# A change to a kernel

A Trainium2 kernel in Tile for eight cores. Each change is traced through the code before it is run; then its result is given, and at the end why.

## The inputs

From the reference program:

~~~python
kernel_name = 'mk_seq_preln_d1_jaxref_r8_d16aee'
_drawn_inputs = setup_float32
def setup_float32(seed: int=0):
    np.random.seed(seed)
    _w = jnp.asarray
    def _L0_attn_setup():
        import jax, jax.numpy as jnp
        import numpy as np
        LN_EPS = 1e-05
        def _phi(x):
            return jax.nn.elu(x) + 1.0
        key = jax.random.key(0)
        ks = jax.random.split(key, 5)
        B, N, D = (4, 1024, 128)
        s = 1.0 / np.sqrt(D)
        return {'H': jax.random.normal(ks[0], (B, N, D), dtype=jnp.float32), 'W_qkv': jax.random.normal(ks[1], (3 * D, D), dtype=jnp.float32) * s, 'b_qkv': jax.random.normal(ks[2], (3 * D,), dtype=jnp.float32) * 0.01, 'W_proj': jax.random.normal(ks[3], (D, D), dtype=jnp.float32) * s, 'b_proj': jax.random.normal(ks[4], (D,), dtype=jnp.float32) * 0.01, 'gamma': jnp.ones((D,), dtype=jnp.float32), 'beta': jnp.zeros((D,), dtype=jnp.float32)}
    _L0_attn_in = _L0_attn_setup()
    def _L0_ffn_setup():
        import jax, jax.numpy as jnp
        import numpy as np
        D_MODEL = 128
        HIDDEN = 512
        N_EXPERTS = 8
        TOP_K = 2
        key = jax.random.key(0)
        k_x, k_r, k_w1, k_w2 = jax.random.split(key, 4)
        x = jax.random.normal(k_x, (2, 128, D_MODEL), dtype=jnp.float32)
        Wr = jax.random.normal(k_r, (D_MODEL, N_EXPERTS), dtype=jnp.float32) * 0.02
        W1 = jax.random.normal(k_w1, (N_EXPERTS, D_MODEL, HIDDEN), dtype=jnp.float32) * 0.02
        W2 = jax.random.normal(k_w2, (N_EXPERTS, HIDDEN, D_MODEL), dtype=jnp.float32) * 0.02
        return {'x': x, 'Wr': Wr, 'W1': W1, 'W2': W2}
    _L0_ffn_in = _L0_ffn_setup()
    _d = {'L0_attn_H': _L0_attn_in['H'], 'L0_attn_W_qkv': _L0_attn_in['W_qkv'], 'L0_attn_b_qkv': _L0_attn_in['b_qkv'], 'L0_attn_W_proj': _L0_attn_in['W_proj'], 'L0_attn_b_proj': _L0_attn_in['b_proj'], 'L0_attn_gamma': _L0_attn_in['gamma'], 'L0_attn_beta': _L0_attn_in['beta'], 'L0_ffn_Wr': _L0_ffn_in['Wr'], 'L0_ffn_W1': _L0_ffn_in['W1'], 'L0_ffn_W2': _L0_ffn_in['W2']}
    _x0 = _d['L0_attn_H']
    _d['L0_attn_H'] = jax.random.normal(jax.random.fold_in(jax.random.key(0), 1), (16, 256, 128), dtype=_x0.dtype)
    del _x0
    return _d
def setup_float32(seed=0):
    import zlib
    import numpy as np
    out = dict(_drawn_inputs(seed))
    spreads = {'L0_attn_gamma': (1.0, 0.2), 'L0_attn_beta': (0.0, 0.1)}
    factors = {'L0_ffn_Wr': 4.756, 'L0_ffn_W1': 4.547, 'L0_ffn_W2': 4.492}
    for name, (base, spread) in spreads.items():
        noise = np.random.default_rng([zlib.crc32(name.encode()), seed]).standard_normal(out[name].shape)
        drawn = base * np.exp(spread * noise) if base else spread * noise
        out[name] = jnp.asarray(drawn.astype(out[name].dtype))
    for name, factor in factors.items():
        out[name] = (out[name] * factor).astype(out[name].dtype)
    return out
def setup_inputs():
    return {k: jnp.asarray(v).astype(jnp.bfloat16) for k, v in setup_float32(0).items()}
~~~

## The kernel

This version passes the check below.

~~~python
import numpy as np
import ml_dtypes
import concourse.tile as tile
import concourse.bass as bass
from concourse import mybir
from concourse.libnrt import PhysicalAddress, get_dma_mask_from_physical, logical_to_physical_core_id
BF = mybir.dt.bfloat16
F32 = mybir.dt.float32
F16 = mybir.dt.float16
I32 = mybir.dt.int32
ALU = mybir.AluOpType
ACT = mybir.ActivationFunctionType
AX = mybir.AxisListType
ET = mybir.EngineType
GROUP = [list(range(8))]
NS = 960
BIG = 12582912.0
def input_shard_spec():
    return {"L0_attn_H": (("core_a", "core_b", "hbm"), None, None)}
def _consts():
    p = np.arange(128)
    ident = np.eye(128)
    cen = ident - 1.0 / 128
    ltri = p[:, None] < p[None, :]
    h_row = p // 8
    h_col = (p // 8 % 4) * 4 + p // 32
    m = h_row[:, None] == h_col[None]
    e = np.arange(8)
    ehx = np.tile(np.concatenate([np.tile(e / 2.0, 4), -0.25 * np.ones(8)])[None], (128, 1))
    cb = np.concatenate([ident, cen, m, ltri, ehx], 1).astype(ml_dtypes.bfloat16)
    sel = np.zeros((128, 2, 2, 128))
    for t2 in range(2):
        for q in range(128):
            sel[q, t2, q % 2, q // 64 * 64 + t2 * 32 + q % 64 // 2] = 1
    sel = sel.reshape(128, 512).astype(ml_dtypes.bfloat16)
    mha = (p // 8 % 4)[:, None] == np.arange(4)[None]
    slot = p[:, None] + 128 * np.arange(8)[None]
    k = np.arange(7)
    row = np.concatenate([
        64 + 64 * e,
        [0], np.full(8, -BIG - 1),
        (k[:, None] + 6 - e[None]).ravel(),
    ])
    cf = np.concatenate([mha, slot, np.tile(row[None], (128, 1))], 1).astype(np.float32)
    return cb, sel, cf
def kernel(tc, ins, outs):
    nc = tc.nc
    H, Wqkv, bqkv = ins["L0_attn_H"], ins["L0_attn_W_qkv"], ins["L0_attn_b_qkv"]
    Wp, bp = ins["L0_attn_W_proj"], ins["L0_attn_b_proj"]
    gamma, beta = ins["L0_attn_gamma"], ins["L0_attn_beta"]
    Wr, W1, W2 = ins["L0_ffn_Wr"], ins["L0_ffn_W1"], ins["L0_ffn_W2"]
    out = outs[0]
    V, S, G, PE = nc.vector, nc.scalar, nc.gpsimd, nc.tensor
    cb_np, sel_np, cf_np = _consts()
    cbd = nc.inline_tensor(cb_np, name="cbd")
    seld = nc.inline_tensor(sel_np, name="seld")
    cfd = nc.inline_tensor(cf_np, name="cfd")
    with (
        tc.sbuf_pool(name="sb", bufs=1) as sb,
        tc.manual_schedule(engines={ET.PE, ET.SP, ET.Activation, ET.DVE, ET.Pool}),
    ):
        def T(shape, dt, name):
            return sb.tile(shape, dt, name=name)
        S.preload_act_table_set("natural_log_exp_and_others")
        h_sb = T([128, 4, 128], BF, "h_sb")
        for b in range(2):
            nc.sync.dma_start(out=h_sb[b * 64:(b + 1) * 64], in_=H[b].rearrange("(t r) d -> r t d", t=4))
        cb = T([128, 552], BF, "cb")
        nc.sync.dma_start(out=cb[:], in_=cbd[:, :])
        wq_sb = T([128, 3, 128], BF, "wq_sb")
        nc.sync.dma_start(out=wq_sb[:], in_=Wqkv[:, :].rearrange("(s p) c -> p s c", p=128))
        wp_sb = T([128, 128], BF, "wp_sb")
        nc.sync.dma_start(out=wp_sb[:], in_=Wp[:, :])
        wr_sb = T([128, 8], BF, "wr_sb")
        nc.sync.dma_start(out=wr_sb[:], in_=Wr[:, :])
        ga_c = T([128, 1], BF, "ga_c")
        nc.sync.dma_start(out=ga_c[:], in_=gamma[:, None])
        cf = T([128, 85], F32, "cf")
        nc.sync.dma_start(out=cf[:], in_=cfd[:, :])
        be_b = T([128, 128], BF, "be_b")
        nc.sync.dma_start(out=be_b[:], in_=beta[None, :].to_broadcast([128, 128]))
        bp_c = T([128, 1], BF, "bp_c")
        nc.sync.dma_start(out=bp_c[:], in_=bp[:, None])
        be_c = T([128, 1], BF, "be_c")
        nc.sync.dma_start(out=be_c[:], in_=beta[:, None])
        wall = T([128, 2, 8, 512], BF, "wall")
        wo = T([128, 7, 2, 512], BF, "wo")
        sel = T([128, 2, 2, 128], BF, "sel")
        for e in range(8):
            nc.sync.dma_start(out=wall[:, 0, e], in_=W1[e])
        nc.sync.dma_start(out=sel[:], in_=seld[:, :].rearrange("p (a b c) -> p a b c", a=2, b=2))
        for e in range(8):
            nc.sync.dma_start(out=wall[:, 1, e].rearrange("p (c d) -> p c d", c=4), in_=W2[e].rearrange("(c p) d -> p c d", p=128))
        bqz = T([128, 384], BF, "bqz")
        V.memset(bqz[:], 0.0)
        zw = T([128, 512], BF, "zw")
        V.memset(zw[:], 0.0)
        V.memset(bqz[0:2, 0:256], 1.0)
        onesq = T([128, 128], BF, "onesq")
        V.memset(onesq[:], 1.0)
        ones16 = T([128, 128], F16, "ones16")
        V.memset(ones16[:], 1.0)
        vx = T([128, 4, 132], BF, "vx")
        V.memset(vx[:, :, 128:132], 1.0)
        lg = T([128, 4, 9], F32, "lg")
        V.memset(lg[:], -3e38)
        rst = T([128, 4, 9], F32, "rst")
        V.memset(rst[:], 0.0)
        V.memset(rst[:, :, 0:1], -3e38)
        eps = T([128, 1], F32, "eps")
        V.memset(eps[:], 1e-5)
        mone = T([128, 1], F32, "mone")
        V.memset(mone[:], -1.0)
        mo = T([128, 9], F32, "mo")
        V.memset(mo[:], 7.0)
        xg = T([128, 1024], BF, "xg")
        ysl = T([128, 8, 128], BF, "ysl")
        V.memset(ysl[64:128, 7], 0.0)
        every = [T([128, 8, 256], BF, f"every{a}") for a in range(2)]
        G.dma_start(out=bqz[0:1, 256:384].rearrange("o (hb ha v) -> o hb ha v", hb=4, ha=4),
                    in_=bqkv[256:384].rearrange("(ha hb v) -> hb ha v", hb=4, ha=4)[None])
        G.dma_start(out=bqz[0:1, 0:256], in_=bqkv[None, 0:256])
        ioi = T([128, NS], I32, "ioi")
        G.iota(ioi[:], pattern=[[1, NS]], base=0, channel_multiplier=0)
        iof = T([128, NS], F16, "iof")
        G.tensor_copy(iof[:], ioi[:])
        ident, cen, mask, ltri, ehx = cb[:, 0:128], cb[:, 128:256], cb[:, 256:384], cb[:, 384:512], cb[:, 512:552]
        mha, slot = cf[:, 0:4], cf[:, 4:12]
        thr8, soff, k56 = cf[:, 12:20], cf[:, 20:29], cf[:, 29:85].rearrange("p (k e) -> p k e", k=7)
        with tc.psum_pool(name="ps", bufs=1) as ps:
            def warm(n, cols=256):
                wm = ps.tile([128, 512], F32, name=f"wm{nc.next_id()}", tag="b1")
                for _ in range(n):
                    PE.matmul(wm[:, 0:cols], lhsT=zw[:, 0:128], rhs=zw[:, 0:cols], start=True, stop=True)
            warm(13)
            HT_ps = ps.tile([128, 512], BF, name="HT_ps", tag="b2")
            for t in range(4):
                PE.transpose(HT_ps[:, t * 128:(t + 1) * 128], h_sb[:, t], ident)
            wT_ps = ps.tile([128, 384], BF, name="wT_ps", tag="b0")
            for s in range(3):
                PE.transpose(wT_ps[:, s * 128:(s + 1) * 128], wq_sb[:, s], ident)
            k_ps = [ps.tile([128, 2, 128], F32, name=f"k_ps{i}", tag=f"b{6 + i}") for i in range(2)]
            for i in range(2):
                PE.matmul(k_ps[i][:], lhsT=onesq[:], rhs=bqz[:, 128:256].unsqueeze(1).to_broadcast([128, 2, 128]), start=True, stop=False)
            wc_ps = ps.tile([128, 8], F32, name="wc_ps", tag="b3")
            PE.matmul(wc_ps[:], lhsT=cen, rhs=wr_sb[:], start=True, stop=True)
            st1 = T([128, 4, 6], F32, "st1")
            mv1 = T([128, 4, 2], F32, "mv1")
            r1 = T([128, 4], F32, "r1")
            xn = T([128, 4, 128], BF, "xn")
            for i in range(2):
                sl = slice(2 * i, 2 * i + 2)
                for t in (2 * i, 2 * i + 1):
                    V.bn_stats(st1[:, t], h_sb[:, t])
                for t in (2 * i, 2 * i + 1):
                    V.bn_aggr(mv1[:, t], st1[:, t])
                S.activation(r1[:, sl], mv1[:, sl, 1], ACT.Ln, bias=eps[:])
                S.activation(r1[:, sl], r1[:, sl], ACT.Exp, scale=-0.5)
            HT = T([128, 512], BF, "HT")
            for t in range(4):
                V.tensor_scalar(xn[:, t], h_sb[:, t], mv1[:, t, 0:1], r1[:, t:t + 1], op0=ALU.subtract, op1=ALU.mult)
            wT = T([128, 384], BF, "wT")
            S.copy(wT[:, 0:256], wT_ps[:, 0:256])
            S.copy(
                wT[:, 256:384].rearrange("p (hb ha v) -> p ha hb v", hb=4, ha=4),
                wT_ps[:, 256:384].rearrange("p (ha hb v) -> p ha hb v", hb=4, ha=4),
            )
            wrc = T([128, 8], F32, "wrc")
            S.copy(wrc[:], wc_ps[:])
            wpz = T([128, 4, 128], BF, "wpz")
            wpv = wp_sb[:].rearrange("e (it ig i2 v) -> e it i2 ig v", it=2, ig=4, i2=2)
            for k in range(4):
                G.tensor_copy(wpz[:, k].rearrange("p (a b c) -> p a b c", a=4, b=4), wpv[:, k // 2, k % 2].unsqueeze(2).to_broadcast([128, 4, 4, 8]))
            gaf = T([128, 1], F32, "gaf")
            G.tensor_copy(gaf[:], ga_c[:])
            gm9 = T([128, 9], F32, "gm9")
            G.tensor_scalar(gm9[:, 8:9], gaf[:], 1.0 / 128, None, op0=ALU.mult)
            G.tensor_scalar(gm9[:, 0:8], wrc[:], gaf[:], None, op0=ALU.mult)
            gmb = T([128, 137], BF, "gmb")
            G.tensor_copy(gmb[:, 128:137], gm9[:])
            gml = T([128, 9], BF, "gml")
            G.tensor_tensor(gml[:], gm9[:], gmb[:, 128:137], op=ALU.subtract)
            wrh = T([128, 8], BF, "wrh")
            G.tensor_copy(wrh[:], wrc[:])
            wrl = T([128, 8], BF, "wrl")
            G.tensor_tensor(wrl[:], wrc[:], wrh[:], op=ALU.subtract)
            q1 = T([128, 4], F32, "q1")
            G.tensor_scalar(q1[:], r1[:], 1.0, None, op0=ALU.add)
            xT_ps = [ps.tile([128, 256], BF, name=f"xT_ps{i}", tag=f"b{5 - i}") for i in range(2)]
            xT = T([128, 512], BF, "xT")
            wz1_ps = ps.tile([128, 4, 128], F32, name="wz1_ps", tag="b0")
            wzb = T([128, 2, 4, 128], BF, "wzb")
            for t in range(2):
                PE.transpose(xT_ps[0][:, t * 128:(t + 1) * 128], xn[:, t], ident)
            S.copy(xT[:, 0:256], xT_ps[0][:])
            for k in range(4):
                PE.matmul(wz1_ps[:, k], lhsT=wpz[:, k], rhs=cen, start=True, stop=True)
            for t in range(2):
                PE.transpose(xT_ps[1][:, t * 128:(t + 1) * 128], xn[:, 2 + t], ident)
            V.tensor_copy(xT[:, 256:512], xT_ps[1][:])
            V.tensor_copy(HT[:], HT_ps[:])
            S.copy(wzb[:, 0], wz1_ps[:])
            V.tensor_scalar(gmb[:, 0:128], cen, gaf[:], None, op0=ALU.mult)
            ek = T([128, 4, 128], BF, "ek")
            kk = T([128, 4, 128], BF, "kk")
            v_ps = ps.tile([128, 4, 128], F32, name="v_ps", tag="b3")
            PE.matmul(v_ps[:], lhsT=onesq[:], rhs=bqz[:, 256:384].unsqueeze(1).to_broadcast([128, 4, 128]), start=True, stop=False)
            for t in range(4):
                PE.matmul(k_ps[t // 2][:, t % 2], lhsT=xT[:, t * 128:(t + 1) * 128], rhs=wT[:, 128:256], start=False, stop=t % 2 == 1)
            for t in range(4):
                PE.matmul(v_ps[:, t], lhsT=xT[:, t * 128:(t + 1) * 128], rhs=wT[:, 256:384], start=False, stop=t == 3)
            q_ps = ps.tile([128, 512], F32, name="q_ps", tag="b0")
            PE.matmul(q_ps[:], lhsT=bqz[:, 0:128], rhs=onesq[:].unsqueeze(1).to_broadcast([128, 4, 128]), start=True, stop=False)
            xv = xT[:].rearrange("p (t b r i) -> p b i t r", t=4, b=2, r=4)
            for b in range(2):
                PE.matmul(q_ps[:, b * 256:(b + 1) * 256], lhsT=wT[:, 0:128], rhs=xv[:, b], start=False, stop=b == 1)
            R_ps = ps.tile([128, 137], F32, name="R_ps", tag="b2")
            PE.matmul(R_ps[:], lhsT=cen, rhs=gmb[:], start=True, stop=False)
            PE.matmul(R_ps[:, 128:137], lhsT=cen, rhs=gml[:], start=False, stop=True)
            Rb = T([128, 137], BF, "Rb")
            Rl = T([128, 9], BF, "Rl")
            for i in range(2):
                sl = slice(2 * i, 2 * i + 2)
                S.activation(ek[:, sl], k_ps[i][:], ACT.Exp, bias=mone[:])
                V.scalar_tensor_tensor(kk[:, sl], k_ps[i][:], 1.0, ek[:, sl], op0=ALU.max, op1=ALU.min)
            eqq = T([128, 512], BF, "eqq")
            S.activation(eqq[:], q_ps[:], ACT.Exp, bias=mone[:])
            S.copy(vx[:, :, 0:128], v_ps[:])
            S.copy(Rb[:], R_ps[:])
            g_ps = [ps.tile([128, 132], F32, name=f"g_ps{b}", tag=f"b{5 - b}") for b in range(2)]
            k1_ps = [ps.tile([128, 1], F32, name=f"k1_ps{b}", tag=f"b{6 + b}") for b in range(2)]
            warm(2)
            for t in range(4):
                for b in range(2):
                    PE.matmul(k1_ps[b][:], lhsT=kk[b * 64:(b + 1) * 64, t], rhs=vx[b * 64:(b + 1) * 64, t, 128:129], start=t == 0, stop=t == 3)
            warm(4)
            bsum = T([128, 1], F32, "bsum")
            V.tensor_reduce(bsum[:], be_b[:], axis=AX.X, op=ALU.add)
            wz1 = T([128, 4, 4, 128], BF, "wz1")
            wz2 = T([128, 4, 4, 128], BF, "wz2")
            wz3 = T([128, 4, 2, 4, 9], BF, "wz3")
            def masked(eng, dst, src, ha):
                eng.tensor_scalar(dst[:, ha], src, mha[:, ha:ha + 1], None, op0=ALU.mult)
            masked(V, wz1, wzb[:, 0], 0)
            kden = T([128, 2, 128], BF, "kden")
            kvbd = T([128, 2, 128], BF, "kvbd")
            for b in range(2):
                V.tensor_scalar(kden[:, b], mask, k1_ps[b][:], None, op0=ALU.mult)
            qT = T([128, 512], BF, "qT")
            V.scalar_tensor_tensor(qT[:], q_ps[:], 1.0, eqq[:], op0=ALU.max, op1=ALU.min)
            for t in range(4):
                for b in range(2):
                    PE.matmul(g_ps[b][:, 0:128], lhsT=kk[b * 64:(b + 1) * 64, t], rhs=vx[b * 64:(b + 1) * 64, t, 0:128], start=t == 0, stop=t == 3)
            for b in range(2):
                V.tensor_tensor(kvbd[:, b], g_ps[b][:, 0:128], mask, op=ALU.mult)
            V.tensor_tensor(Rl[:], R_ps[:, 128:137], Rb[:, 128:137], op=ALU.subtract)
            D_ps = ps.tile([128, 2, 2, 2, 4, 16], F32, name="D_ps", tag="b6")
            U_ps = ps.tile([128, 2, 2, 2, 4, 16], F32, name="U_ps", tag="b7")
            qv = qT[:].rearrange("p (b it ig i2 j) -> p b ig it i2 j", b=2, it=2, ig=4, i2=2)
            def heads(dst, w_):
                for b in range(2):
                    for hb in range(4):
                        for ig in range(4):
                            PE.matmul(dst[ig * 32:ig * 32 + 32, :, :, b, hb, :], lhsT=w_[:, b, hb * 32:hb * 32 + 32], rhs=qv[:, b, ig],
                                      start=True, stop=True)
            heads(D_ps, kden)
            heads(U_ps, kvbd)
            mix = ps.tile([128, 76], F32, name="mix", tag="b1")
            wz3_ps, lb_ps = mix[:, 0:36].rearrange("p (k c) -> p k c", k=4), mix[:, 36:76].rearrange("p (k c) -> p k c", k=5)
            for k in range(4):
                PE.matmul(wz3_ps[:, k], lhsT=wpz[:, k], rhs=Rb[:, 128:137], start=True, stop=False)
                PE.matmul(wz3_ps[:, k], lhsT=wpz[:, k], rhs=Rl[:], start=False, stop=True)
            for t in range(4):
                for n, r in enumerate((wrh, wrl)):
                    PE.matmul(lb_ps[:, t], lhsT=HT[:, t * 128:(t + 1) * 128], rhs=r[:], start=n == 0, stop=n == 1)
            for n, r in enumerate((wrh, wrl)):
                PE.matmul(lb_ps[:, 4], lhsT=be_c[:].to_broadcast([128, 128]), rhs=r[:], start=n == 0, stop=n == 1)
            wz2_ps = ps.tile([128, 4, 128], F32, name="wz2_ps", tag="b2")
            for k in range(4):
                PE.matmul(wz2_ps[:, k], lhsT=wpz[:, k], rhs=Rb[:, 0:128], start=True, stop=True)
            rinv = T([128, 2, 256], F32, "rinv")
            oT = T([128, 4, 128], BF, "oT")
            Dh = D_ps[:].rearrange("p it i2 b hb j -> p it (i2 b hb j)")
            Uh = U_ps[:].rearrange("p it i2 b hb j -> p it (i2 b hb j)")
            for it in range(2):
                S.activation(rinv[:, it], Dh[:, it], ACT.Ln)
            for it in range(2):
                S.activation(rinv[:, it], rinv[:, it], ACT.Exp, scale=-1.0)
            S.copy(wzb[:, 1], wz2_ps[:])
            masked(V, wz1, wzb[:, 0], 1)
            masked(V, wz1, wzb[:, 0], 2)
            lgb = T([128, 4, 8], F32, "lgb")
            V.tensor_tensor(lgb[:], lb_ps[:, 0:4], q1[:].unsqueeze(2).to_broadcast([128, 4, 8]), op=ALU.mult)
            masked(V, wz1, wzb[:, 0], 3)
            V.tensor_tensor(lgb[:], lgb[:], lb_ps[:, 4].unsqueeze(1).to_broadcast([128, 4, 8]), op=ALU.add)
            wz3b = T([128, 2, 4, 9], BF, "wz3b")
            V.tensor_copy(wz3b[:, 0], wz3_ps)
            for it in range(2):
                V.scalar_tensor_tensor(oT[:, 2 * it:2 * it + 2].rearrange("p a b -> p (a b)"), rinv[:, it], 1e6, Uh[:, it], op0=ALU.min, op1=ALU.mult)
                if it == 0:
                    V.tensor_tensor(wz3b[:, 1], wz3_ps, wz3b[:, 0], op=ALU.subtract)
            for ha in range(4):
                masked(V, wz3, wz3b[:], ha)
            for ha in (2, 3):
                S.activation(wz2[:, ha], wzb[:, 1], ACT.Copy, scale=mha[:, ha:ha + 1])
            base = T([128, 4, 128], F32, "base")
            for t in range(4):
                G.tensor_scalar(base[:, t], h_sb[:, t], mv1[:, t, 0:1], q1[:, t:t + 1], op0=ALU.subtract, op1=ALU.mult)
            bmean = T([128, 1], F32, "bmean")
            G.tensor_scalar(bmean[:], bsum[:], 1.0 / 128, None, op0=ALU.mult)
            bcen = T([128, 128], F32, "bcen")
            G.tensor_scalar(bcen[:], be_b[:], bmean[:], None, op0=ALU.subtract)
            G.tensor_tensor(base[:], base[:], bcen[:].unsqueeze(1).to_broadcast([128, 4, 128]), op=ALU.add)
            mub = T([128, 4], F32, "mub")
            G.tensor_scalar(mub[:], mv1[:, :, 0], bmean[:], None, op0=ALU.add)
            P1 = [ps.tile([128, 2, 128], F32, name=f"P1{i}", tag=f"b{4 * i}") for i in range(2)]
            P3 = ps.tile([128, 4, 9], F32, name="P3", tag="b3")
            P2 = [ps.tile([128, 2, 128], F32, name=f"P2{i}", tag=f"b{(2, 5)[i]}") for i in range(2)]
            bpl = bp_c[:].to_broadcast([128, 128])
            for dst, r, n in ((P1[0], cen, 2), (P1[1], cen, 2), (P2[0], Rb[:, 0:128], 2), (P2[1], Rb[:, 0:128], 2)):
                PE.matmul(dst[:], lhsT=bpl, rhs=r.unsqueeze(1).to_broadcast([128, n, 128]), start=True, stop=False)
            for n, r in enumerate((Rb[:, 128:137], Rl[:])):
                PE.matmul(P3[:], lhsT=bpl, rhs=r.unsqueeze(1).to_broadcast([128, 4, 9]), start=n == 0, stop=False)
            for ks, hs in (((0, 1), (2, 3, 0, 1)), ((2, 3), (2, 3)), ((2, 3), (0, 1))):
                for k in ks:
                    for ha in hs:
                        PE.matmul(P1[ha // 2][:, ha % 2], lhsT=oT[:, k], rhs=wz1[:, ha, k], start=False, stop=k == 3 and ha % 2 == 1)
            for ha in (2, 3):
                for k in range(4):
                    PE.matmul(P2[1][:, ha % 2], lhsT=oT[:, k], rhs=wz2[:, ha, k], start=False, stop=k == 3 and ha % 2 == 1)
            for hl in range(2):
                for k in range(4):
                    for ha in range(4):
                        PE.matmul(P3[:, ha], lhsT=oT[:, k], rhs=wz3[:, ha, hl, k], start=False, stop=hl == 1 and k == 3 and ha == 3)
            ss2 = T([128, 4], F32, "ss2")
            st2 = T([128, 2, 6], F32, "st2")
            mv2 = T([128, 2, 2], F32, "mv2")
            junk = T([128, 4, 128], BF, "junk")
            for t in range(2):
                S.activation(junk[:, t], P1[0][:, t], ACT.Square, accum_out=ss2[:, t:t + 1])
            for t in range(2):
                V.bn_stats(st2[:, t], P1[1][:, t])
            for t in range(2):
                V.bn_aggr(mv2[:, t], st2[:, t])
            for ha in (0, 1):
                masked(V, wz2, wzb[:, 1], ha)
            for ha in (0, 1):
                for k in range(4):
                    PE.matmul(P2[0][:, ha % 2], lhsT=oT[:, k], rhs=wz2[:, ha, k], start=False, stop=k == 3 and ha % 2 == 1)
            r2 = T([128, 4], F32, "r2")
            S.activation(r2[:, 0:2], ss2[:, 0:2], ACT.Ln, bias=eps[:], scale=1.0 / 128)
            S.activation(r2[:, 2:4], mv2[:, :, 1], ACT.Ln, bias=eps[:])
            S.activation(r2[:], r2[:], ACT.Exp, scale=-0.5)
            lgv = lg[:, :, 1:9]
            V.tensor_tensor(lgv, P3[:, :, 0:8], r2[:].unsqueeze(2).to_broadcast([128, 4, 8]), op=ALU.mult)
            V.tensor_tensor(lgv, lgv, lgb[:], op=ALU.add)
            seen = T([128, 4, 9], F32, "seen")
            V.tensor_tensor_scan(seen[:].rearrange("p a b -> p (a b)"), rst[:].rearrange("p a b -> p (a b)"), lg[:].rearrange("p a b -> p (a b)"), 0.0, op0=ALU.add, op1=ALU.max)
            m1 = seen[:, :, 8]
            eq = T([128, 4, 9], F32, "eq")
            V.tensor_tensor(eq[:], seen[:], m1.unsqueeze(2).to_broadcast([128, 4, 9]), op=ALU.is_equal)
            oh = T([128, 4, 8], BF, "oh")
            V.tensor_tensor(oh[:], eq[:, :, 1:9], eq[:, :, 0:8], op=ALU.subtract)
            mu = T([128, 4], F32, "mu")
            V.tensor_tensor(mu[:], P3[:, :, 8], r2[:], op=ALU.mult)
            t1 = T([128, 4, 128], F32, "t1")
            xs = T([128, 4, 128], F32, "xs")
            ss3 = T([128, 4], F32, "ss3")
            for t in (2, 3, 0, 1):
                S.activation(t1[:, t], P2[t // 2][:, t % 2], ACT.Copy, scale=r2[:, t:t + 1])
                G.tensor_tensor(xs[:, t], t1[:, t], base[:, t], op=ALU.add)
            for t in (2, 3, 0, 1):
                S.activation(junk[:, t], xs[:, t], ACT.Square, accum_out=ss3[:, t:t + 1])
            r3 = T([128, 4], F32, "r3")
            S.activation(r3[:], ss3[:], ACT.Ln, bias=eps[:], scale=1.0 / 128)
            S.activation(r3[:], r3[:], ACT.Exp, scale=-0.5)
            xc = T([128, 4, 128], BF, "xc")
            G.tensor_copy(xc[:], xs[:])
            S.preload_act_table_set("gelu_and_others")
        with tc.psum_pool(name="fps", bufs=1, reuse_waits="tile") as fp:
            def warm(n, cols=256):
                wm = fp.tile([128, 512], F32, name=f"wm{nc.next_id()}", tag="pr")
                for _ in range(n):
                    PE.matmul(wm[:, 0:cols], lhsT=zw[:, 0:128], rhs=zw[:, 0:cols], start=True, stop=True)
            rk = fp.tile([128, 5, 8], F32, name="rk", tag="rk")
            PE.matmul(rk[:].rearrange("p a b -> p (a b)"), lhsT=onesq[:], rhs=ehx, start=True, stop=False)
            warm(4)
            for u in range(4):
                PE.matmul(rk[:, u + 1:5], lhsT=onesq[:], rhs=oh[:, u].unsqueeze(1).to_broadcast([128, 4 - u, 8]), start=False, stop=False)
            PE.matmul(rk[:, 0:4], lhsT=ltri, rhs=oh[:], start=False, stop=True)
            warm(10)
            V.tensor_scalar(mo[:, 1:9], rk[:, 4], 0.9985 / 64, BIG, op0=ALU.mult, op1=ALU.add)
            ge = T([128, 4, 8], F32, "ge")
            V.tensor_tensor(ge[:], rk[:, 0:4], thr8.unsqueeze(1).to_broadcast([128, 4, 8]), op=ALU.is_ge)
            cum = T([128, 9], F32, "cum")
            V.tensor_tensor_scan(cum[:], soff, mo[:], 0.0, op0=ALU.add, op1=ALU.add)
            V.tensor_tensor(ge[:], ge[:], oh[:], op=ALU.mult)
            ro = T([128, 4, 16], F32, "ro")
            V.tensor_tensor(ro[:, :, 0:8], rk[:, 0:4], oh[:], op=ALU.mult)
            V.scalar_tensor_tensor(ro[:, :, 8:16], cum[:, 0:8].unsqueeze(1).to_broadcast([128, 4, 8]), 64.0, ge[:], op0=ALU.mult, op1=ALU.mult)
            pos = T([128, 4], F32, "pos")
            V.tensor_reduce(pos[:], ro[:], axis=AX.X, op=ALU.add)
            le = T([128, 7, 8], F32, "le")
            V.tensor_tensor(le[:], cum[:, 1:9].unsqueeze(1).to_broadcast([128, 7, 8]), k56, op=ALU.is_le)
            eoff = T([128, 7], F32, "eoff")
            V.tensor_reduce(eoff[:], le[:], axis=AX.X, op=ALU.add)
            eoi = T([128, 7], I32, "eoi")
            V.tensor_scalar(eoi[:], eoff[:], 7.0, None, op0=ALU.min)
            for k in range(7):
                eng = G if k % 2 else nc.sync
                reg = eng.value_load(eoi[0:1, k:k + 1], min_val=0, max_val=7)
                eng.dma_start(out=wo[:, k].unsqueeze(2), in_=wall[:, :, bass.ds(reg, 1)])
            P_ = [T([128, NS], BF, f"P{t}") for t in range(4)]
            xg_ps = [fp.tile([128, 512], F32, name=f"xg_ps{i}", tag=f"x{i}") for i in range(2)]
            half = (slice(0, 512), slice(512, NS))
            dg = T([128, 4, 128], F16, "dg")
            def w(layer, tl, c):
                return wall[:, layer, tl, c * 128:c * 128 + 128] if tl < 8 else wo[:, tl - 8, layer, c * 128:c * 128 + 128]
            h_ps, hT = {}, {}
            def layer1(pr):
                n = 2 if pr < 7 else 1
                h_ps[pr] = fp.tile([128, 4, 128], F32, name=f"h_ps{pr}", tag="h", bufs=2)
                hT[pr] = T([128, 4, 128], BF, f"hT{pr}")
                for q in range(n):
                    for c in range(4):
                        PE.matmul(h_ps[pr][:, c, q * 64:q * 64 + 64], lhsT=w(0, 2 * pr + q, c), rhs=xg[:, pr * 128 + q * 64:pr * 128 + q * 64 + 64], start=True, stop=True)
                S.activation(hT[pr][:, :, 0:64 * n], h_ps[pr][:, :, 0:64 * n], ACT.Gelu)
            def layer2(pr0):
                for pr in (pr0, pr0 + 1):
                    n = 2 if pr < 7 else 1
                    for c in range(4):
                        for q in range(n):
                            PE.matmul(y_ps[q * 64:q * 64 + 64, pr % 4], lhsT=hT[pr][:, c, q * 64:q * 64 + 64], rhs=w(1, 2 * pr + q, c), start=c == 0, stop=c == 3)
                if pr0 < 6:
                    V.tensor_copy(ysl[:, pr0:pr0 + 2], y_ps[:, pr0 % 4:pr0 % 4 + 2])
                else:
                    V.tensor_copy(ysl[:, 6], y_ps[:, 2])
                    V.tensor_copy(ysl[0:64, 7], y_ps[0:64, 3])
            def gather(i, ts, build=True):
                n = half[i].stop - half[i].start
                for t in ts:
                    if build:
                        V.tensor_scalar(P_[t][:, half[i]], iof[:, half[i]], pos[:, t:t + 1], r3[:, t:t + 1], op0=ALU.is_equal, op1=ALU.mult)
                    PE.matmul(xg_ps[i][:, 0:n], lhsT=xc[:, t], rhs=P_[t][:, half[i]], start=t == 0, stop=t == 3)
            gather(0, range(4))
            S.copy(xg[:, half[0]], xg_ps[0][:])
            gather(1, range(2))
            layer1(0)
            layer1(1)
            gather(1, (2, 3))
            S.copy(xg[:, half[1]], xg_ps[1][:, 0:NS - 512])
            for t in range(4):
                V.tensor_scalar(dg[:, t], ident, pos[:, t:t + 1], None, op0=ALU.mult)
            pr_ps = fp.tile([128, 2, 2, 2, 64], F32, name="pr_ps", tag="pr")
            prow = T([128, 512], F16, "prow")
            for t in range(4):
                PE.matmul(pr_ps[:, t // 2, :, t % 2, :], lhsT=ones16[:], rhs=dg[:, t], start=True, stop=True)
            S.copy(prow[:], pr_ps[:].rearrange("p a b t r -> p (a b t r)"))
            lg2 = T([128, 4, 8], F32, "lg2")
            V.scalar_tensor_tensor(lg2[:], oh[:], -1e30, lgv, op0=ALU.mult, op1=ALU.add)
            m2 = T([128, 4], F32, "m2")
            V.tensor_reduce(m2[:], lg2[:], axis=AX.X, op=ALU.max)
            z = T([128, 4], F32, "z")
            V.tensor_tensor(z[:], m1, m2[:], op=ALU.subtract)
            V.tensor_tensor(z[:], z[:], r3[:], op=ALU.mult)
            S.activation(z[:], z[:], ACT.Tanh, scale=0.5)
            zb = T([128, 4], BF, "zb")
            PT = [T([128, 512], BF, f"PT{s}") for s in range(8)]
            xz = T([128, 4, 128], BF, "xz")
            def perm(pr):
                V.tensor_scalar(PT[pr][:], prow[:], slot[:, pr:pr + 1], None, op0=ALU.is_equal)
            def unsort(pr, halves=(0, 1)):
                for a in halves:
                    for s in range(2):
                        PE.matmul(out_ps[2 * a + s][:], lhsT=PT[pr][:, a * 256 + s:a * 256 + 256:2], rhs=ysl[:, pr], start=pr == 0, stop=pr == 7)
            G.tensor_tensor(mu[:], mu[:], mub[:], op=ALU.add)
            for t in range(4):
                G.tensor_scalar(xz[:, t], xs[:, t], mu[:, t:t + 1], None, op0=ALU.add)
            V.tensor_scalar(zb[:], z[:], 0.5, 0.5, op0=ALU.mult, op1=ALU.add)
            X_ps = fp.tile([128, 4, 128], F32, name="X_ps", tag="x1")
            zp = T([128, 4], F32, "zp")
            X = T([128, 4, 128], F32, "X")
            y_ps = fp.tile([128, 4, 128], F32, name="y_ps", tag="x0")
            perm(0)
            perm(1)
            layer1(2)
            layer1(3)
            layer2(0)
            perm(2)
            perm(3)
            layer1(4)
            layer1(5)
            out_ps = [fp.tile([128, 128], F32, name=f"out_ps{t}", tag=g) for t, g in enumerate(("rk", "pr", "sp", "y0"))]
            unsort(0)
            unsort(1)
            perm(4)
            perm(5)
            layer2(2)
            layer1(6)
            layer1(7)
            perm(6)
            perm(7)
            unsort(2)
            unsort(3)
            for k in range(4):
                a, s = divmod(k, 2)
                for t2 in range(2):
                    PE.matmul(X_ps[:, k], lhsT=sel[:, t2, s], rhs=xz[:, 2 * a + t2], start=t2 == 0, stop=t2 == 1)
            S.copy(X[:], X_ps[:])
            layer2(4)
            zp_ps = fp.tile([128, 4], F32, name="zp_ps", tag="x1")
            for k in range(4):
                a, s = divmod(k, 2)
                for t2 in range(2):
                    PE.matmul(zp_ps[:, k:k + 1], lhsT=sel[:, t2, s], rhs=zb[:, 2 * a + t2:2 * a + t2 + 1], start=t2 == 0, stop=t2 == 1)
            unsort(4)
            unsort(5)
            layer2(6)
            V.tensor_copy(zp[:], zp_ps[:])
            for a in range(2):
                for pr in (6, 7):
                    unsort(pr, (a,))
            res = [T([128, 2, 128], BF, f"res{a}") for a in range(2)]
            for k in range(4):
                V.scalar_tensor_tensor(res[k // 2][:, k % 2], out_ps[k][:], zp[:, k:k + 1], X[:, k], op0=ALU.mult, op1=ALU.add)
            with tc.collective(replica_groups=GROUP, shared_outs=[e[:] for e in every], sems=4) as cc:
                for arm in tc.SwitchCoreId([ET.Pool], n=256):
                    rank = arm.logical % 8
                    me = arm.pa.phys
                    route = []
                    for r in range(8):
                        src = logical_to_physical_core_id(arm.logical - rank + r, arm.node_id_4, trn_type="TRN2")
                        dst = logical_to_physical_core_id(arm.logical - rank, arm.node_id_4, trn_type="TRN2")
                        route.append((src, dst, get_dma_mask_from_physical(src, dst)))
                    src, dst, mask = route[rank]
                    assert src == me, (src, me)
                    to = PhysicalAddress.from_phys(dst, node_id=arm.node_id_4)
                    for a in range(2):
                        for b in range(2):
                            rows = slice(b * 64, b * 64 + 64)
                            cc.remote_dma(every[a][rows, rank], res[a][rows].rearrange("p s d -> p (s d)"), remote_sem=cc.sems[2 * a + b],
                                          pid=to.pnc, routing_id=to.rid, dma_engine_mask=mask)
                    if rank == 0:
                        for k in range(4):
                            cc.wait_inc(cc.sems[k], sum(bin(m).count("1") for _, _, m in route), acquire=[every[k // 2][k % 2 * 64:k % 2 * 64 + 64]])
            ov = out.rearrange("(r b) (a y s) d -> a b y r (s d)", r=8, b=2, a=2, s=2)
            with tc.If(nc.partition_id() == 0):
                for a in range(2):
                    for b, eng in ((0, nc.sync), (1, nc.scalar)):
                        eng.dma_start(out=ov[a, b], in_=every[a][b * 64:(b + 1) * 64])
~~~

## The check

Each version is built for the chip and then run in the instruction-level simulator with its race detector on. The run must end, and the outputs must be finite and agree with the reference within bounds. A version can fail by a data race, a semaphore race, a deadlock, NaN or inf, wrong values, a read of memory that it has not written, or a refusal by the build. The simulator fills memory that was never written with NaN and refuses most reads of bytes that still belong to an earlier tile. Tile gives a tile its slot at its first write; tiles of one tag take their slots in the order in which the code first writes them, while other ready work may be reordered; a deadlock over slots is found when the kernel is built.

## Change 1, to the kernel above

~~~diff
--- before.py
+++ after.py
@@ -116,7 +116,7 @@
         xg = T([128, 1024], BF, "xg")
         ysl = T([128, 8, 128], BF, "ysl")
         V.memset(ysl[64:128, 7], 0.0)
-        every = [T([128, 8, 256], BF, f"every{a}") for a in range(2)]
+        every = [T([128, 7, 256], BF, f"every{a}") for a in range(2)]
         G.dma_start(out=bqz[0:1, 256:384].rearrange("o (hb ha v) -> o hb ha v", hb=4, ha=4),
                     in_=bqkv[256:384].rearrange("(ha hb v) -> hb ha v", hb=4, ha=4)[None])
         G.dma_start(out=bqz[0:1, 0:256], in_=bqkv[None, 0:256])
@@ -363,32 +363,35 @@
             V.tensor_tensor(oh[:], eq[:, :, 1:9], eq[:, :, 0:8], op=ALU.subtract)
             mu = T([128, 4], F32, "mu")
             V.tensor_tensor(mu[:], P3[:, :, 8], r2[:], op=ALU.mult)
-            t1 = T([128, 4, 128], F32, "t1")
+            t1 = T([128, 2, 128], F32, "t1")
             xs = T([128, 4, 128], F32, "xs")
+            xc = T([128, 4, 128], BF, "xc")
             ss3 = T([128, 4], F32, "ss3")
-            for t in (2, 3, 0, 1):
-                S.activation(t1[:, t], P2[t // 2][:, t % 2], ACT.Copy, scale=r2[:, t:t + 1])
-                G.tensor_tensor(xs[:, t], t1[:, t], base[:, t], op=ALU.add)
+            for t in (2, 3):
+                S.activation(t1[:, t - 2], P2[1][:, t - 2], ACT.Copy, scale=r2[:, t:t + 1])
+                G.tensor_tensor(xs[:, t], t1[:, t - 2], base[:, t], op=ALU.add)
+            G.tensor_copy(xc[:, 2:4], xs[:, 2:4])
+            for t in (0, 1):
+                V.scalar_tensor_tensor(xs[:, t], P2[0][:, t], r2[:, t:t + 1], base[:, t], op0=ALU.mult, op1=ALU.add)
+            G.tensor_copy(xc[:, 0:2], xs[:, 0:2])
             for t in (2, 3, 0, 1):
                 S.activation(junk[:, t], xs[:, t], ACT.Square, accum_out=ss3[:, t:t + 1])
             r3 = T([128, 4], F32, "r3")
             S.activation(r3[:], ss3[:], ACT.Ln, bias=eps[:], scale=1.0 / 128)
             S.activation(r3[:], r3[:], ACT.Exp, scale=-0.5)
-            xc = T([128, 4, 128], BF, "xc")
-            G.tensor_copy(xc[:], xs[:])
             S.preload_act_table_set("gelu_and_others")
         with tc.psum_pool(name="fps", bufs=1, reuse_waits="tile") as fp:
-            def warm(n, cols=256):
-                wm = fp.tile([128, 512], F32, name=f"wm{nc.next_id()}", tag="pr")
+            def warm(n, tag, cols=256):
+                wm = fp.tile([128, 512], F32, name=f"wm{nc.next_id()}", tag=tag)
                 for _ in range(n):
                     PE.matmul(wm[:, 0:cols], lhsT=zw[:, 0:128], rhs=zw[:, 0:cols], start=True, stop=True)
+            warm(4, "rk")
             rk = fp.tile([128, 5, 8], F32, name="rk", tag="rk")
             PE.matmul(rk[:].rearrange("p a b -> p (a b)"), lhsT=onesq[:], rhs=ehx, start=True, stop=False)
-            warm(4)
             for u in range(4):
                 PE.matmul(rk[:, u + 1:5], lhsT=onesq[:], rhs=oh[:, u].unsqueeze(1).to_broadcast([128, 4 - u, 8]), start=False, stop=False)
             PE.matmul(rk[:, 0:4], lhsT=ltri, rhs=oh[:], start=False, stop=True)
-            warm(10)
+            warm(6, "pr")
             V.tensor_scalar(mo[:, 1:9], rk[:, 4], 0.9985 / 64, BIG, op0=ALU.mult, op1=ALU.add)
             ge = T([128, 4, 8], F32, "ge")
             V.tensor_tensor(ge[:], rk[:, 0:4], thr8.unsqueeze(1).to_broadcast([128, 4, 8]), op=ALU.is_ge)
@@ -398,21 +401,24 @@
             ro = T([128, 4, 16], F32, "ro")
             V.tensor_tensor(ro[:, :, 0:8], rk[:, 0:4], oh[:], op=ALU.mult)
             V.scalar_tensor_tensor(ro[:, :, 8:16], cum[:, 0:8].unsqueeze(1).to_broadcast([128, 4, 8]), 64.0, ge[:], op0=ALU.mult, op1=ALU.mult)
+            le = T([128, 7, 8], F32, "le")
+            V.tensor_tensor(le[:], cum[:, 1:9].unsqueeze(1).to_broadcast([128, 7, 8]), k56, op=ALU.is_le)
             pos = T([128, 4], F32, "pos")
             V.tensor_reduce(pos[:], ro[:], axis=AX.X, op=ALU.add)
-            le = T([128, 7, 8], F32, "le")
-            V.tensor_tensor(le[:], cum[:, 1:9].unsqueeze(1).to_broadcast([128, 7, 8]), k56, op=ALU.is_le)
             eoff = T([128, 7], F32, "eoff")
             V.tensor_reduce(eoff[:], le[:], axis=AX.X, op=ALU.add)
             eoi = T([128, 7], I32, "eoi")
             V.tensor_scalar(eoi[:], eoff[:], 7.0, None, op0=ALU.min)
-            for k in range(7):
-                eng = G if k % 2 else nc.sync
-                reg = eng.value_load(eoi[0:1, k:k + 1], min_val=0, max_val=7)
-                eng.dma_start(out=wo[:, k].unsqueeze(2), in_=wall[:, :, bass.ds(reg, 1)])
+            for k in (0, 2, 1, 4, 3, 6, 5):
+                if k in (2, 4, 6):
+                    reg = nc.sync.value_load(eoi[0:1, k:k + 1], min_val=0, max_val=7)
+                    nc.sync.dma_start(out=wo[:, k].unsqueeze(2), in_=wall[:, :, bass.ds(reg, 1)])
+                else:
+                    reg = G.value_load(eoi[0:1, k:k + 1], min_val=0, max_val=7)
+                    G.tensor_copy(wo[:, k].unsqueeze(2), wall[:, :, bass.ds(reg, 1)])
             P_ = [T([128, NS], BF, f"P{t}") for t in range(4)]
-            xg_ps = [fp.tile([128, 512], F32, name=f"xg_ps{i}", tag=f"x{i}") for i in range(2)]
-            half = (slice(0, 512), slice(512, NS))
+            part = (slice(0, 256), slice(256, 512), slice(512, NS))
+            xg_ps = [fp.tile([128, p_.stop - p_.start], F32, name=f"xg_ps{i}", tag=("x0", "x1", "y0")[i]) for i, p_ in enumerate(part)]
             dg = T([128, 4, 128], F16, "dg")
             def w(layer, tl, c):
                 return wall[:, layer, tl, c * 128:c * 128 + 128] if tl < 8 else wo[:, tl - 8, layer, c * 128:c * 128 + 128]
@@ -436,26 +442,19 @@
                 else:
                     V.tensor_copy(ysl[:, 6], y_ps[:, 2])
                     V.tensor_copy(ysl[0:64, 7], y_ps[0:64, 3])
-            def gather(i, ts, build=True):
-                n = half[i].stop - half[i].start
-                for t in ts:
-                    if build:
-                        V.tensor_scalar(P_[t][:, half[i]], iof[:, half[i]], pos[:, t:t + 1], r3[:, t:t + 1], op0=ALU.is_equal, op1=ALU.mult)
-                    PE.matmul(xg_ps[i][:, 0:n], lhsT=xc[:, t], rhs=P_[t][:, half[i]], start=t == 0, stop=t == 3)
-            gather(0, range(4))
-            S.copy(xg[:, half[0]], xg_ps[0][:])
-            gather(1, range(2))
+            def scatter(i):
+                for t in range(4):
+                    V.tensor_scalar(P_[t][:, part[i]], iof[:, part[i]], pos[:, t:t + 1], r3[:, t:t + 1], op0=ALU.is_equal, op1=ALU.mult)
+            def gather(i):
+                for t in range(4):
+                    PE.matmul(xg_ps[i][:], lhsT=xc[:, t], rhs=P_[t][:, part[i]], start=t == 0, stop=t == 3)
+                S.copy(xg[:, part[i]], xg_ps[i][:])
+            scatter(0)
+            gather(0)
+            scatter(1)
+            gather(1)
             layer1(0)
             layer1(1)
-            gather(1, (2, 3))
-            S.copy(xg[:, half[1]], xg_ps[1][:, 0:NS - 512])
-            for t in range(4):
-                V.tensor_scalar(dg[:, t], ident, pos[:, t:t + 1], None, op0=ALU.mult)
-            pr_ps = fp.tile([128, 2, 2, 2, 64], F32, name="pr_ps", tag="pr")
-            prow = T([128, 512], F16, "prow")
-            for t in range(4):
-                PE.matmul(pr_ps[:, t // 2, :, t % 2, :], lhsT=ones16[:], rhs=dg[:, t], start=True, stop=True)
-            S.copy(prow[:], pr_ps[:].rearrange("p a b t r -> p (a b t r)"))
             lg2 = T([128, 4, 8], F32, "lg2")
             V.scalar_tensor_tensor(lg2[:], oh[:], -1e30, lgv, op0=ALU.mult, op1=ALU.add)
             m2 = T([128, 4], F32, "m2")
@@ -465,6 +464,10 @@
             V.tensor_tensor(z[:], z[:], r3[:], op=ALU.mult)
             S.activation(z[:], z[:], ACT.Tanh, scale=0.5)
             zb = T([128, 4], BF, "zb")
+            for t in range(4):
+                V.tensor_scalar(dg[:, t], ident, pos[:, t:t + 1], None, op0=ALU.mult)
+            V.tensor_scalar(zb[:], z[:], 0.5, 0.5, op0=ALU.mult, op1=ALU.add)
+            scatter(2)
             PT = [T([128, 512], BF, f"PT{s}") for s in range(8)]
             xz = T([128, 4, 128], BF, "xz")
             def perm(pr):
@@ -476,54 +479,59 @@
             G.tensor_tensor(mu[:], mu[:], mub[:], op=ALU.add)
             for t in range(4):
                 G.tensor_scalar(xz[:, t], xs[:, t], mu[:, t:t + 1], None, op0=ALU.add)
-            V.tensor_scalar(zb[:], z[:], 0.5, 0.5, op0=ALU.mult, op1=ALU.add)
+            pr_ps = fp.tile([128, 2, 2, 2, 64], F32, name="pr_ps", tag="pr")
+            prow = T([128, 512], F16, "prow")
             X_ps = fp.tile([128, 4, 128], F32, name="X_ps", tag="x1")
             zp = T([128, 4], F32, "zp")
             X = T([128, 4, 128], F32, "X")
             y_ps = fp.tile([128, 4, 128], F32, name="y_ps", tag="x0")
+            layer1(2)
+            layer1(3)
+            for t in range(4):
+                PE.matmul(pr_ps[:, t // 2, :, t % 2, :], lhsT=ones16[:], rhs=dg[:, t], start=True, stop=True)
+            S.copy(prow[:], pr_ps[:].rearrange("p a b t r -> p (a b t r)"))
             perm(0)
             perm(1)
-            layer1(2)
-            layer1(3)
             layer2(0)
+            zp_ps = fp.tile([128, 4], F32, name="zp_ps", tag="sp")
+            for k in range(4):
+                a, s = divmod(k, 2)
+                for t2 in range(2):
+                    PE.matmul(zp_ps[:, k:k + 1], lhsT=sel[:, t2, s], rhs=zb[:, 2 * a + t2:2 * a + t2 + 1], start=t2 == 0, stop=t2 == 1)
+            V.tensor_copy(zp[:], zp_ps[:])
+            gather(2)
             perm(2)
             perm(3)
-            layer1(4)
-            layer1(5)
+            layer2(2)
             out_ps = [fp.tile([128, 128], F32, name=f"out_ps{t}", tag=g) for t, g in enumerate(("rk", "pr", "sp", "y0"))]
             unsort(0)
             unsort(1)
+            layer1(4)
+            layer1(5)
             perm(4)
             perm(5)
-            layer2(2)
+            unsort(2)
+            unsort(3)
             layer1(6)
             layer1(7)
+            layer2(4)
             perm(6)
             perm(7)
-            unsort(2)
-            unsort(3)
             for k in range(4):
                 a, s = divmod(k, 2)
                 for t2 in range(2):
                     PE.matmul(X_ps[:, k], lhsT=sel[:, t2, s], rhs=xz[:, 2 * a + t2], start=t2 == 0, stop=t2 == 1)
             S.copy(X[:], X_ps[:])
-            layer2(4)
-            zp_ps = fp.tile([128, 4], F32, name="zp_ps", tag="x1")
-            for k in range(4):
-                a, s = divmod(k, 2)
-                for t2 in range(2):
-                    PE.matmul(zp_ps[:, k:k + 1], lhsT=sel[:, t2, s], rhs=zb[:, 2 * a + t2:2 * a + t2 + 1], start=t2 == 0, stop=t2 == 1)
+            layer2(6)
             unsort(4)
             unsort(5)
-            layer2(6)
-            V.tensor_copy(zp[:], zp_ps[:])
             for a in range(2):
                 for pr in (6, 7):
                     unsort(pr, (a,))
             res = [T([128, 2, 128], BF, f"res{a}") for a in range(2)]
             for k in range(4):
                 V.scalar_tensor_tensor(res[k // 2][:, k % 2], out_ps[k][:], zp[:, k:k + 1], X[:, k], op0=ALU.mult, op1=ALU.add)
-            with tc.collective(replica_groups=GROUP, shared_outs=[e[:] for e in every], sems=4) as cc:
+            with tc.collective(replica_groups=GROUP, shared_outs=[e[:] for e in every], sems=8) as cc:
                 for arm in tc.SwitchCoreId([ET.Pool], n=256):
                     rank = arm.logical % 8
                     me = arm.pa.phys
@@ -535,16 +543,22 @@
                     src, dst, mask = route[rank]
                     assert src == me, (src, me)
                     to = PhysicalAddress.from_phys(dst, node_id=arm.node_id_4)
-                    for a in range(2):
-                        for b in range(2):
-                            rows = slice(b * 64, b * 64 + 64)
-                            cc.remote_dma(every[a][rows, rank], res[a][rows].rearrange("p s d -> p (s d)"), remote_sem=cc.sems[2 * a + b],
-                                          pid=to.pnc, routing_id=to.rid, dma_engine_mask=mask)
-                    if rank == 0:
-                        for k in range(4):
-                            cc.wait_inc(cc.sems[k], sum(bin(m).count("1") for _, _, m in route), acquire=[every[k // 2][k % 2 * 64:k % 2 * 64 + 64]])
+                    if rank:
+                        for a in range(2):
+                            for c in range(4):
+                                rows = slice(c * 32, c * 32 + 32)
+                                cc.remote_dma(every[a][rows, rank - 1], res[a][rows].rearrange("p s d -> p (s d)"), remote_sem=cc.sems[4 * a + c],
+                                              pid=to.pnc, routing_id=to.rid, dma_engine_mask=mask)
+                    else:
+                        cc.wait_entry_barrier(synchronizes=[e[:] for e in every])
+                        for k in range(8):
+                            cc.wait_inc(cc.sems[k], sum(bin(m).count("1") for _, _, m in route[1:]), acquire=[every[k // 4][k % 4 * 32:k % 4 * 32 + 32]])
+            own = out.rearrange("(r b) (a y s) d -> a r b y (s d)", r=8, b=2, a=2, s=2)
+            nc.sync.dma_start(out=own[0, 0], in_=res[0][:].rearrange("(b y) s d -> b y (s d)", b=2))
+            nc.scalar.dma_start(out=own[1, 0], in_=res[1][:].rearrange("(b y) s d -> b y (s d)", b=2))
             ov = out.rearrange("(r b) (a y s) d -> a b y r (s d)", r=8, b=2, a=2, s=2)
             with tc.If(nc.partition_id() == 0):
-                for a in range(2):
-                    for b, eng in ((0, nc.sync), (1, nc.scalar)):
-                        eng.dma_start(out=ov[a, b], in_=every[a][b * 64:(b + 1) * 64])
+                for k in range(8):
+                    a, b, h = k // 4, k // 2 % 2, k % 2
+                    eng = nc.scalar if k % 2 else nc.sync
+                    eng.dma_start(out=ov[a, b, h * 32:h * 32 + 32, 1:8], in_=every[a][k % 4 * 32:k % 4 * 32 + 32])
~~~

### Trace

1. The diff, in order.
- `every[a]`: [128,8,256] becomes [128,7,256].
- `t1` shrinks to two slots. `xs` for t=0,1 moves to Vector, reading PSUM `P2[0]`. `xc` is written in two halves by GpSimd.
- `warm` takes a tag: four matmuls in "rk" before `rk`, six in "pr" after it.
- `le` moves above `pos`. `wo` slots 0,1,3,5 are filled by GpSimd copies, 2,4,6 by sync DMAs.
- `xg_ps` becomes three tiles in x0, x1, y0, with columns 0:256, 256:512, 512:960.
- `dg`, `zb`, `pr_ps`, `prow`, `zp_ps` (now tag "sp"), `perm`, `unsort`, `layer1` and `layer2` are reordered.
- Collective: eight semaphores, 32-row pieces, seven senders, an explicit entry barrier on rank 0.
- `own`: two local stores of `res`; the conditional stores cover r=1..7.

2. Indices around `xs`. t=2,3 use `P2[1][:, t - 2]` and `t1[:, t - 2]`, so indices 0 and 1. t=0,1 use `P2[0][:, t]`. `P2[0]` has shape [128,2,128], so all are in range. The Vector instruction has one PSUM tensor (`P2[0]`), an SBUF tensor (`base`) and a [128,1] fp32 scalar. The Trainium skill's PSUM page allows at most one PSUM tensor input to a Vector instruction, so this is legal. `base` was finished earlier by `G.tensor_tensor(base[:], ...bcen...)`. Each half of `xc` follows the matching `xs` writes, and both are tracked by tile.

3. Does warming in "rk" damage `rk`? The warm tile is written by the PE and never read; `rk` takes the slot next and opens with `start=True`, which overwrites all 40 columns. Later matmuls have `start=False`. The six "pr" matmuls are in another bank. No bits are lost.

4. PSUM bank count: rk, pr, x0, x1, y0, sp, and h with two buffers make 8 banks of 2 KiB. The largest gather tile is 448 × 4 = 1792 bytes, inside a bank.

5. Can slots deadlock? By tag, in code order:
- rk: warm, `rk`, `out_ps[0]`. The last `rk` reader is `ro`, long before `unsort(0)`.
- pr: warm, `pr_ps`, `out_ps[1]`. `S.copy(prow...)` precedes `unsort(0)`.
- sp: `zp_ps`, `out_ps[2]`. `V.tensor_copy(zp[:], zp_ps[:])` precedes `unsort(0)`.
- y0: `xg_ps[2]`, `out_ps[3]`. `gather(2)` with its copy precedes `unsort(0)`.
- x0: `xg_ps[0]`, `y_ps`. The copy in `gather(0)` precedes `layer2(0)`.
- x1: `xg_ps[1]`, `X_ps`. The copy in `gather(1)` precedes the late X matmuls.
Every successor's first write stands after its predecessor's last reader, so code order itself is a workable order.

6. Does the longer Vector queue make a cycle? `zb` waits for Tanh, which follows Gelu 0 and 1 on Scalar, which need `layer1(0)` and `layer1(1)`, which stand behind gathers 0 and 1 on the PE. Scatters 0 and 1 stand before `zb` on Vector. `scatter(2)` waits behind `zb`, but only `gather(2)` needs it, and that is later on the PE. No cycle.

7. Columns against `layer1`. pr=0,1 read 0:256 (gather 0). pr=2,3 read 256:512 (gather 1). pr=4 reads 512:640, and the last, pr=7 with n=1, reads 896:960; `gather(2)` precedes both. Columns from 960 are not read.

8. `layer2` and `unsort`. `layer2(0)` fills y slots 0,1; `layer2(2)` fills 2,3; `layer2(4)` refills 0,1 after the first copy to `ysl`; `layer2(6)` fills slot 2 and the lower half of 3. `unsort` runs 0,1 then 2,3 then 4,5 then 6,7 per half, with `start` at 0 and `stop` at 7. Each pair's `perm` and `ysl` copy is earlier. `ysl[64:128, 7]` is still zeroed by memset. The single-element groups in `zp_ps` finish one after another, so clearing the bank's bits loses no open sum.

9. The expert copies. `wall[:, :, bass.ds(reg, 1)]` has shape [128,2,1,512], equal to `wo[:, k].unsqueeze(2)`. Both are SBUF, legal for GpSimd. The register is bounded 0..7. Order (0,2,1,4,3,6,5) covers all seven slots; `layer1(4)` reads slots 0,1 and `layer1(7)` reads slot 6. The printed lines show a register offset only on the DMA form before; nothing here contradicts its use on a copy.

10. Collective. Rank r sends `res[a][32c:32c+32]` to `every[a][..., r-1]` with semaphore 4a+c. First: r=1, slot 0, semaphore 0. Last: r=7, slot 6, semaphore 7. Rank 0 waits, for k=0..7, on the masks of `route[1:]` and acquires rows 32(k%4) of `every[k // 4]`: the same pairs. Rank 0 no longer sends, so it would not meet the entry barrier through a send; `cc.wait_entry_barrier(synchronizes=...)` stands before its waits. The count is one full set of seven senders, so a partial set cannot meet it.

11. Final stores. k=3: a=0, b=1, h=1, source rows 96:128, destination y 32:64 of b=1, r=1..7, which matches p = 64b + y. Row r=0 comes from `own[a, 0]`, disjoint from 1:8.

12. Could the unconditional `own` stores clash between cores? Cores 1..7 also write r=0 of `out`. If `out` were one buffer for eight cores this would race. The printed lines do not tell where `out` lives; `ins` is sharded by core and `out` is a per-core argument of the same program. The failure cannot be derived.

13. The riskiest shape: `res[0][:].rearrange("(b y) s d -> b y (s d)", b=2)`. Taken literally the pattern is [64 rows,2],[1 row,64],[1,256], so a non-leading dim steps partitions. The Trainium skill's DMA page warns that such an SBUF pattern mis-addresses, because the DGE takes the partition from dim 0. Does the literal form survive? 64 × one row equals the outer step, so the two dims fold exactly into [row,128], a plain full-tile pattern; the DRAM side folds y with (s d) into [32768,2],[1,16384]. Both sides hold 32768 elements in the same order. Whether the builder folds them is not printed. Without folding the fault would be real; with it the store is right. This stays open.

14. Weighing: slots, PSUM groups, semaphore counts and indices close. Two open points remain, the partition split of `res` and the home of `out`; neither is certain from the lines. The riskiest new access is the `own` store, saved by the exact 64-to-1 step ratio that lets its partition dims merge. The forecast is a pass, with moderate doubt.

Verdict before the run: it passes the check (chance of passing: 66 in 100).

### Result

The version read memory that it had not written, or went out of bounds.

~~~text
concourse.bass_interp.WorkerFailure: Worker process crashed during simulation: 1 (exit code 1), 2 (exit code 1), 3 (exit code 1), 4 (exit code 1), 5 (exit code 1), 6 (exit code 1), 7 (exit code 1), 8 (exit code 1)
Worker 1 raised ValueError: res0_990: access pattern [[16384, 2], [1, 16384]] at element offset 0, with 2-byte elements, spans bytes [0, 32768) of each partition, counted from the tensor's first byte there, but the tensor's bytes there are [0, 512). On trn2 a run past the end does not wrap into the next partition: it lands on whatever is allocated after the tensor in the same one. Keep the access inside the tensor, or allocate one tensor that covers the whole range
(The other workers' errors are in this exception's `raised`, and on stderr.)
~~~

## Trying a fix

Step 13 found this fault. The message's [[16384, 2], [1, 16384]] on res0_990 is its `b=2` split with y and (s d) joined: 16384 is 64 rows of 256 elements, so each partition's run spans 32768 bytes against 512. `res[1]` repeats it. A repair must give each store one leading partition range.

~~~diff
--- before.py
+++ after.py
@@ -555,6 +555,7 @@
                             cc.wait_inc(cc.sems[k], sum(bin(m).count("1") for _, _, m in route[1:]), acquire=[every[k // 4][k % 4 * 32:k % 4 * 32 + 32]])
             own = out.rearrange("(r b) (a y s) d -> a r b y (s d)", r=8, b=2, a=2, s=2)
-            nc.sync.dma_start(out=own[0, 0], in_=res[0][:].rearrange("(b y) s d -> b y (s d)", b=2))
-            nc.scalar.dma_start(out=own[1, 0], in_=res[1][:].rearrange("(b y) s d -> b y (s d)", b=2))
+            for b in range(2):
+                nc.sync.dma_start(out=own[0, 0, b], in_=res[0][b * 64:(b + 1) * 64].rearrange("p s d -> p (s d)"))
+                nc.scalar.dma_start(out=own[1, 0, b], in_=res[1][b * 64:(b + 1) * 64].rearrange("p s d -> p (s d)"))
             ov = out.rearrange("(r b) (a y s) d -> a b y r (s d)", r=8, b=2, a=2, s=2)
             with tc.If(nc.partition_id() == 0):
~~~

Each source is now 64 partitions of 256 elements, 512 bytes apiece, and `own[a, 0, b]` is 64 rows of 256, so no later dim steps partitions and p = 64b + y still holds. Two more DMAs are added and no tile. A fault hidden so far may show: the unconditional stores on cores 1 to 7 if `out` is one buffer, the explicit entry barrier, or the register-offset copies. These keep the chance moderate. Chance of passing: 72 in 100.

The patched version passed the check.

The run confirms that four stores by partition slice cure the fault; the patched version was not run on a chip. It gives up no part of the change and adds two DMAs. "Step 13 found this fault" says too much: step 13 named the risk and left it open, and the forecast was a pass. The doubts about unconditional `own` stores, the entry barrier and the register-offset copies did not show as failures.

## Why change 1 failed

In an SBUF operand of a DMA only dim 0 selects partitions; every later dim steps along one partition's row. The Trainium skill's DMA page gives this rule, and the error message says the same of a run past the tensor's end. Before the change, `res` was read only through row slices such as `res[a][rows].rearrange("p s d -> p (s d)")`, which keep all partitions in dim 0. A chip would be harmed: by that page such a pattern builds and runs, so `out` would get unrelated SBUF bytes.

The trace in hindsight. Step 13 went wrong. It wrote the right pattern, cited the right warning, then leaned on "the two dims fold exactly into [row,128]", while admitting that the fold is not printed. Its own figures allowed a second fold: 64 × 256 = 16384, so y and (s d) join into [1,16384], which it used on the DRAM side only. An equal element order in flat indexing is no defence, since later dims never change partition. Step 14 called this the riskiest access, yet let the unproved merge carry the pass.

Step 10 says that rank 0 waits. `cc.wait_inc` without blocking executes nothing; `acquire=` makes the later `ov` stores, which read `every`, wait for the counts. Its sums over `route[1:]` and the row pairs hold.

Step 12's doubt was not this failure: the patched version keeps the `own` stores unconditional on every core and passes. The bank count of eight, the 1792 bytes and the `k=3` rows recount correctly.

To carry over. When a DMA is rewritten so that the SBUF side splits its partition dim in a `rearrange`, write out its [step, count] list and check that everything after dim 0 fits inside one row. If it does not, split by partition slices into separate DMAs, or keep all the partitions in dim 0 and do the blocking on the DRAM side.
